# A change to a kernel

A Trainium2 kernel in raw Bass. Each change is traced through the code before it is run; then its result is given, and at the end why.

## The inputs

From the reference program:

~~~python
kernel_name = 'mk_sandwich_d1_jaxref_r4_44d4f3'
~~~

The reference program's inputs, by name, type and shape:

~~~text
L0_attn_hidden_states: float32 [2, 1024, 512]
L0_attn_Wq: float32 [512, 512]
L0_attn_bq: float32 [512]
L0_attn_Wk: float32 [512, 512]
L0_attn_bk: float32 [512]
L0_attn_Wv: float32 [512, 512]
L0_attn_bv: float32 [512]
L0_ffn_Wg: float32 [512, 8]
L0_ffn_W1: float32 [8, 512, 704]
L0_ffn_W3: float32 [8, 512, 704]
L0_ffn_W2: float32 [8, 704, 512]
L0_ffn_sw1: float32 [512, 704]
L0_ffn_sw3: float32 [512, 704]
L0_ffn_sw2: float32 [704, 512]
~~~

## The kernel

This version passes the check below. Parts that the changes do not touch are left out, as marked.

~~~python
from contextlib import ExitStack
import concourse.bass as bass
from concourse import mybir
ALU = mybir.AluOpType
ACT = mybir.ActivationFunctionType
AXX = mybir.AxisListType.X
F32 = mybir.dt.float32
F32R = mybir.dt.float32r
BF16 = mybir.dt.bfloat16
U32 = mybir.dt.uint32
P = 128
T = 2048
SEQ = 1024
D = 512
HEADS = 16
HD = 32
NB = 8
E = 8
H = 704
CAP = 256
TOP = 62
EPS = 1e-5
# ... lines 23 to 28 stand in the diff
class Slot:
    def __init__(self, sem):
        self.sem, self.count = sem, 0
    def next(self):
        self.count += 16
        return Mark(self.sem, self.count)
class Ring:
    def __init__(self, bufs, slots=None, first=()):
        self.bufs, self.n = bufs, -1
        self.busy = [list(first) for _ in bufs]
        self.slots = slots
    def take(self):
        self.n += 1
        i = self.n % len(self.bufs)
        free, self.busy[i] = self.busy[i], []
        return i, self.bufs[i], free
class Queues:
    def __init__(self, sems):
        self.q = {e: [] for e in ("pe", "dve", "act", "pool", "sp")}
        self.sem = sems
        self.count = {e: 0 for e in sems}
    def do(self, e, fn, after=(), mark=True):
        inc = None
        out = None
        if mark:
            self.count[e] += 1
            inc = (self.sem[e], 1)
            out = Mark(self.sem[e], self.count[e])
        self.q[e].append((tuple(after), fn, inc))
        return out
    def dma(self, e, slot, fn, after=()):
        m = slot.next()
        self.q[e].append((tuple(after), fn, (slot.sem, 16)))
        return m
    def emit(self, e, eng):
        reached = {}
        for after, fn, inc in self.q[e]:
            need = {}
            for m in after:
                if m is not None and m.count > need.get(id(m.sem), (0, None))[0]:
# ... lines 69 to 74 left out
            if inc is not None:
                ins.then_inc(inc[0], inc[1])
def sandwich(nc, x, wq, bq, wk, bk, wv, bv, wg, w1, w3, w2, s1, s3, s2, out):
    xf = x.rearrange("b t d -> (b t) d")
# ... lines 79 to 85 stand in the diff
    shd = nc.dram_tensor("scr_sh", (T, D), F32, kind="Internal").ap()
    xdd = nc.dram_tensor("scr_xd", (E * CAP, D), F32, kind="Internal").ap()
    h2d = nc.dram_tensor("scr_h2", (T // 2, D), F32, kind="Internal").ap()
    oed = nc.dram_tensor("scr_oe", (E * CAP, D), F32, kind="Internal").ap()
    qrows = qtok.rearrange("t (h d) -> (t h) d", d=HD)
    crows = ctxd.rearrange("t (h d) -> (t h) d", d=HD)
    with ExitStack() as top:
        sems = {e: top.enter_context(nc.semaphore(f"s_{e}")) for e in ("pe", "dve", "act", "pool")}
        Q = Queues(sems)
        do, dma = Q.do, Q.dma
        names = iter(range(1000))
        def slot():
# ... lines 98 to 105 stand in the diff
            if e == "act":
                return do(e, lambda g: g.activation(dst, src, ACT.Copy), after)
            return do(e, lambda g: g.tensor_copy(dst, src), after)
        def tt(dst, a, b, op, after, e="dve"):
            return do(e, lambda g: g.tensor_tensor(dst, a, b, op), after)
        def ts(dst, a, s1_, s2_, op0, op1, after, e="dve"):
            if op1 is None:
                return do(e, lambda g: g.tensor_scalar(dst, a, s1_, None, op0), after)
            return do(e, lambda g: g.tensor_scalar(dst, a, s1_, s2_, op0, op1), after)
        def act(dst, src, fn, after, **kw):
            return do("act", lambda g: g.activation(dst, src, fn, **kw), after)
        def red(dst, src, op, after):
            return do("dve", lambda g: g.tensor_reduce(dst, src, AXX, op), after)
        def mm(ps, a, b, start, stop, after=(), mark=False):
            return do("pe", lambda g: g.matmul(ps, a, b, start=start, stop=stop, skip_group_check=True),
                      after, mark=mark)
        def tr(ps, a, idn, after=(), mark=False):
            return do("pe", lambda g: g.transpose(ps, a, idn), after, mark=mark)
        def split(hi, lo, src, e_hi, after):
            a = copy(e_hi, hi, src, after)
# ... lines 126 to 132 stand in the diff
        wghl = sb(top, "wghl", [P, 4, 2, E], F32R)
        wt8 = sb(top, "wt8", [P, E])
        e256 = sb(top, "e256", [P, E])
        mhalf = sb(top, "mhalf", [P, 1])
        FG = sb(top, "FG", [P, 16], U32)
        GK = sb(top, "GK", [P, 16])
        GC = sb(top, "GC", [P, 16, HD])
# ... lines 140 to 144 left out
        STC = Ring([sb(top, f"STC{i}", [P, 16]) for i in range(4)])
        early = ExitStack()
        tri = sb(early, "tri", [P, P])
        sel = sb(early, "sel", [P, 4, 16])
        bqk = sb(early, "bqk", [P, 2, 4])
# ... lines 150 to 158 stand in the diff
        k0 = do("pool", lambda g: g.memset(mhalf[:, :], -0.5))
        m_half = k0
# ... lines 161 to 168 stand in the diff
        k0 = do("pool", lambda g: g.affine_select(out=sel[:, :, :], in_=sel[:, :, :], compare_op=ALU.is_ge, fill=0.0,
                                                  base=0, pattern=[[128, 4], [-32, 16]], channel_multiplier=1), [k0])
        m_sel = do("pool", lambda g: g.affine_select(out=sel[:, :, :], in_=sel[:, :, :], compare_op=ALU.is_ge,
                                                     fill=0.0, base=31, pattern=[[-128, 4], [32, 16]],
                                                     channel_multiplier=-1), [k0])
        for i in range(E):
            do("pool", lambda g, i=i: g.memset(wt8[:, i:i + 1], float(E - i)))
            m_e = do("pool", lambda g, i=i: g.memset(e256[:, i:i + 1], float(CAP * i)))
        m_cst = m_e
        NRM = [sb(early, f"NRM{b}", [16, SEQ]) for b in range(2)]
        TV = [sb(early, f"TV{b}", [16, 64]) for b in range(2)]
        TI = [sb(early, f"TI{b}", [16, 64], U32) for b in range(2)]
        IDF = [sb(early, f"IDF{b}", [16, 64]) for b in range(2)]
        FD = [sb(early, f"FD{b}", [16, 2, 64]) for b in range(2)]
        FS = [sb(early, f"FS{b}", [16, 2, 64]) for b in range(2)]
# ... lines 184 to 189 stand in the diff
        m_bias = Mark(cs.sem, 64)
        m_wg = []
        def load_bias():
            dma("sp", cs, lambda g: g.dma_start(bqk[:, 0, :], bq.rearrange("(c p) -> p c", p=P),
                                                allow_slow_non_contiguous=True))
            dma("sp", cs, lambda g: g.dma_start(bqk[:, 1, :], bk.rearrange("(c p) -> p c", p=P),
# ... lines 196 to 203 left out
        def product3(ps, lh, ll, rh, rl, start, stop, after=(), mark=False):
# ... lines 205 to 208 left out
        fence = []
# ... lines 210 to 232 left out
        QS = Ring(QS0, [slot() for _ in QS0])
        KS = Ring(KS0, [slot() for _ in KS0])
        VS = Ring(VS0, [slot() for _ in VS0])
        m_ig = {}
        gs_slots = [slot() for _ in range(4)]
        gm, m_gt = [], {}
# ... lines 239 to 245 left out
        heads, vq = {}, {}
        def load_head(n, after=()):
# ... lines 248 to 252 left out
            for part, l in enumerate((0, 1, 1)):
                mq = dma("sp", QS.slots[qi], lambda g, part=part, l=l: g.dma_start(
                    f(qb[32 * part:32 * part + 32, :]), qd[l, rows, toks]), qfree + list(after))
            for part, l in enumerate((0, 1, 0)):
                mk = dma("sp", KS.slots[ki], lambda g, part=part, l=l: g.dma_start(
                    f(kb[32 * part:32 * part + 32, :]), kd[l, rows, toks]), kfree + list(after))
            heads[n] = dict(qi=qi, q=qb, ki=ki, k=kb, mq=mq, mk=mk)
        def load_v(m, after=()):
            b, q4 = divmod(m, 4)
# ... lines 262 to 279 stand in the diff
            zt = r2[:, 4, :]
            WH = sb(st, "WH", [P, 4, 3 * D], F32R)
            WL = sb(st, "WL", [P, 4, 3 * D], F32R)
            wraw = Ring([rb[:, :, i * D:(i + 1) * D] for i in range(2)], [slot(), slot()])
            stt = Ring([sb(st, f"stt{i}", [P, 16]) for i in range(4)])
            hn = Ring([CXB[1], CXB[2], sb(st, "hn", [P, D])])
# ... lines 286 to 291 stand in the diff
            pj = Ring(banks[0:4])
            tp = Ring([banks[4], banks[5]])
            ps_n = wide[:, 0:512]
            qtp = Ring([wide[:, 512:1024]])
            xload = []
            def load_x(t):
                i, b, free = xr.take()
# ... lines 299 to 364 left out
            def proj_group(g4):
# ... lines 366 to 443 left out
                for j in range(4):
                    pi, pb, pfree = pj.take()
                    for k in range(4):
                        m_p = product3(pb[:, :], HTb[:, 0, k, j * P:(j + 1) * P], HTb[:, 1, k, j * P:(j + 1) * P],
                                       WH[:, k, 2 * D:3 * D], WL[:, k, 2 * D:3 * D], k == 0, k == 3,
# ... lines 449 to 467 stand in the diff
            def topk_round(b, r):
                N_, V_, I_ = NRM[b], TV[b], TI[b]
                prev = [tk[b]["m"]] if r else list(m_nrm[2 * b:2 * b + 2])
                v8 = V_[:, 8 * r:8 * r + 8]
                i8 = I_[:, 8 * r:8 * r + 8]
                a = do("dve", lambda g: g.max(v8, N_[:, :]), prev)
                b_ = do("dve", lambda g: g.max_index(i8, v8, N_[:, :]), [a])
                if r < 7:
                    b_ = do("dve", lambda g: g.match_replace(N_[:, :], v8, N_[:, :], -1.0), [a, b_])
                tk[b]["m"] = b_
# ... lines 478 to 542 left out
        def h_x1(t):
# ... lines 544 to 549 left out
            m_s = dma("sp", x1_slots[t % 4], lambda g: g.dma_start(x1d[t * P:(t + 1) * P, :], xb[:, :]),
# ... lines 551 to 554 left out
        def h_mean2(t):
            d = hs[t]
            d["m_r"] = norm_scale(loads[t][4][:, :], d["sb"], [d["m_x1"]])
        with ExitStack() as st:
# ... lines 559 to 591 stand in the diff
                a1 = copy("dve", GS[:, :, 32:64], G[:, r, :], gm[8 * b + 4:8 * b + 8] + begun + gs_busy)
                a2 = copy("dve", GS[:, :, 64:96], G[:, r, :], [])
                a3 = tt(GS[:, :, 0:32], G[:, r, :], f(GS[:, :, 32:64]), ALU.subtract, [a1])
                wi, wb, wfree = W_.take()
                for k in range(8):
                    m_t = tr(wb[0:96, k * P:(k + 1) * P], f(GS[:, k, :]), ident[:, :],
                             [a2, a3] + wfree + begun, mark=(k == 7))
                gs_busy[:] = [m_t]
                m_gt[b] = copy("act", GT[:, r, :].rearrange("p r (z t) -> p r z t", z=3)[:, :, 0:3:2, :],
                               wb[0:96, :].rearrange("p (r z t) -> p r z t", r=8, z=2), [m_t] + begun)
# ... lines 602 to 845 stand in the diff
                for i in (2 * m, 2 * m + 1):
                    b, g = divmod(i, 8)
                    sc.append(dma("pool", sc_slots[i % 2], lambda e, b=b, g=g, i=i: e.indirect_dma_start(
                        out=crows, out_offset=bass.IndirectOffsetOnAxis(ap=ISC[:, b, g:g + 1], axis=0),
                        in_=GC[:, i, :], in_offset=None,
                        bounds_check=T * HEADS - 1, oob_is_err=False),
# ... lines 852 to 904 stand in the diff
        early.close()
        with ExitStack() as st:
            XT = Ring([sb(st, f"XT{i}", [P, 2, 4, 512], F32R) for i in range(2)])
# ... lines 908 to 914 left out
            HH = sb(st, "HH", [P, 2, 6, 512], F32R)
            h2s = [slot() for _ in range(2)]
            SIL = Ring([sb(st, f"SIL{i}", [P, 512]) for i in range(2)], first=fence_ct)
# ... lines 918 to 993 left out
                def take(t, di, ps, m_p):
                    oi, ob, of = OUTR.take()
                    m_o = copy("act", ob[:, :], ps, [m_p] + of)
                    DN.busy[di].append(m_o)
                    dst = dst_of(t)
                    m_st = dma("sp", OUTR.slots[oi], lambda g: g.dma_start(dst, ob[:, :]), [m_o])
                    OUTR.busy[oi].append(m_st)
                    marks.append(m_st)
# ... lines 1002 to 1279 left out
                    def take(t, di, ps, m_p):
                        k_(t, di, ps, m_p)
                        if q == 0:
                            work()
# ... lines 1284 to 1290 left out
                    def take(t, di, ps, m_p):
                        combine(4 * g + t, ps, [m_p], lambda a: DN.busy[di].append(a))
                        if t % 2 == 1:
                            conclude(4 * g + t - 1)
                            conclude(4 * g + t)
                        if t < 2:
                            fetch(4 * g + t + 2, False)
                    down(4, hr, take)
        every = finals + stores + qkstore + qtstore + vstore + x1_marks + scat + m_sh + m_oe + h2_marks \
# ... lines 1300 to 1317 left out
def Q_last(Q, e):
    return Mark(Q.sem[e], Q.count[e])
# ... lines 1320 to 1333 left out
    for i, (shape, dtype) in enumerate(_OUTS):
# ... lines 1335 to 1340 left out
~~~

## The check

Each version is built for the chip and then run in the instruction-level simulator with its race detector on. The run must end, and the outputs must be finite and agree with the reference within bounds. A version can fail by a data race, a semaphore race, a deadlock, NaN or inf, wrong values, a read of memory that it has not written, or a refusal by the build. The simulator fills memory that was never written with NaN and refuses most reads of bytes that still belong to an earlier tile.

## Change 1, to the kernel above

~~~diff
--- before.py
+++ after.py
@@ -23,6 +23,7 @@
 SCALE = HD ** -0.5
 FAR = 4096.0
 FAR_ROW = 1048576.0
+VW = HD + 2
 class Mark:
     def __init__(self, sem, count):
         self.sem, self.count = sem, count
@@ -79,7 +80,7 @@
     outf = out.rearrange("b t d -> (b t) d")
     qd = nc.dram_tensor("scr_q", (2, D, T), F32, kind="Internal").ap()
     kd = nc.dram_tensor("scr_k", (2, D, T), F32, kind="Internal").ap()
-    vd = nc.dram_tensor("scr_v", (T, 2 * D), F32, kind="Internal").ap()
+    vd = nc.dram_tensor("scr_v", (T, HEADS * VW), F32, kind="Internal").ap()
     qtok = nc.dram_tensor("scr_qtok", (T, D), F32, kind="Internal").ap()
     ctxd = nc.dram_tensor("scr_ctx", (T, D), F32, kind="Internal").ap()
     x1d = nc.dram_tensor("scr_x1", (T, D), F32, kind="Internal").ap()
@@ -98,8 +99,10 @@
             return Slot(top.enter_context(nc.semaphore(f"d{next(names)}")))
         def sb(stack, name, shape, dt=F32):
             return stack.enter_context(nc.sbuf_tensor(name, shape, dt))
-        banks = [top.enter_context(nc.psum_tensor(f"bank{i}", [P, 512], F32)) for i in range(6)]
+        banks = [top.enter_context(nc.psum_tensor(f"bank{i}", [P, 512], F32)) for i in range(4)]
         wide = top.enter_context(nc.psum_tensor("wide", [P, 1024], F32))
+        wide2 = top.enter_context(nc.psum_tensor("wide2", [P, 1024], F32))
+        banks += [wide2[:, 0:512], wide2[:, 512:1024]]
         def f(ap):
             return ap.bitcast(F32)
         def copy(e, dst, src, after):
@@ -126,7 +129,6 @@
             b = tt(lo, src, f(hi), ALU.subtract, list(after) + [a])
             return [a, b]
         ident = sb(top, "ident", [P, P])
-        swap = sb(top, "swap", [P, P])
         trib = sb(top, "trib", [P, P], BF16)
         onesb = sb(top, "onesb", [P, P], BF16)
         wgs = sb(top, "wgs", [P, 4, E])
@@ -150,9 +152,9 @@
         bvb = sb(early, "bvb", [P, D])
         IG = sb(early, "IG", [P, 2, 8], U32)
         G = sb(early, "G", [P, 16, HD])
-        QS0 = [sb(early, f"QSe{i}", [96, SEQ], F32R) for i in range(2)]
-        KS0 = [sb(early, f"KSe{i}", [96, SEQ], F32R) for i in range(2)]
-        VS0 = [sb(early, "VSe", [P, 9, 2, 192], F32R)]
+        QS0 = [sb(early, f"QSe{i}", [97, SEQ], F32R) for i in range(2)]
+        KS0 = [sb(early, f"KSe{i}", [97, SEQ], F32R) for i in range(2)]
+        VS0 = [sb(early, "VSe", [P, 9, 4 * VW])]
         k0 = do("pool", lambda g: g.memset(ident[:, :], 0.0))
         m_id = do("pool", lambda g: g.affine_select(out=ident[:, :], in_=ident[:, :], compare_op=ALU.not_equal,
                                                     fill=1.0, base=0, pattern=[[-1, P]], channel_multiplier=1), [k0])
@@ -161,8 +163,6 @@
         k0 = do("pool", lambda g: g.memset(tri[:, :], 1.0))
         k0 = do("pool", lambda g: g.affine_select(out=tri[:, :], in_=tri[:, :], compare_op=ALU.is_ge,
                                                   fill=0.0, base=0, pattern=[[1, P]], channel_multiplier=-1), [k0])
-        do("pool", lambda g: g.tensor_copy(swap[:, 0:64], ident[:, 64:128]), [m_id])
-        m_swap = do("pool", lambda g: g.tensor_copy(swap[:, 64:128], ident[:, 0:64]), [m_id])
         m_tri = do("pool", lambda g: g.tensor_copy(trib[:, :], tri[:, :]), [k0])
         m_ones = do("pool", lambda g: g.memset(onesb[:, :], 1.0))
         k0 = do("pool", lambda g: g.memset(sel[:, :, :], 1.0))
@@ -184,6 +184,7 @@
         EQ = [sb(early, f"EQ{b}", [16, 2, 64]) for b in range(2)]
         RC = sb(early, "RC", [16, 2])
         zs = slot()
+        m_krow = [do("pool", lambda g, b=b: g.memset(f(b[96:97, :]), -1.0)) for b in KS0]
         m_rc = do("pool", lambda g: g.iota(RC[:, :], [[SEQ * HEADS, 2]], base=0, channel_multiplier=1,
                                            allow_small_or_imprecise_dtypes=True))
         cs = slot()
@@ -262,18 +263,12 @@
             vi, vb, vfree = VS.take()
             t0 = b * SEQ
             fr = vfree + list(after)
+            cols = slice(q4 * 4 * VW, (q4 + 1) * 4 * VW)
             s = VS.slots[vi]
-            def part(r, j, rows):
-                for a in range(2):
-                    v = f(vb[0:r, j, a, 64:192])
-                    w_ = vd[t0 + rows.start:t0 + rows.stop, q4 * 256 + a * 128:q4 * 256 + a * 128 + 128]
-                    if r == 128:
-                        w_ = w_.rearrange("(j p) c -> p j c", p=P)
-                    m = dma("sp", s, lambda g, v=v, w_=w_: g.dma_start(v, w_), fr)
-                return m
-            part(64, 0, slice(0, 64))
-            part(128, slice(1, 8), slice(64, 960))
-            mv = part(64, 8, slice(960, 1024))
+            dma("sp", s, lambda g: g.dma_start(vb[0:64, 0, :], vd[t0:t0 + 64, cols]), fr)
+            dma("sp", s, lambda g: g.dma_start(
+                vb[:, 1:8, :], vd[t0 + 64:t0 + 960, cols].rearrange("(j p) c -> p j c", p=P)), fr)
+            mv = dma("sp", s, lambda g: g.dma_start(vb[64:128, 8, :], vd[t0 + 960:t0 + SEQ, cols]), fr)
             vq[m] = dict(i=vi, v=vb, m=mv)
         with ExitStack() as st:
             xr = Ring([r2[:, i, :] for i in range(4)], [slot() for _ in range(4)])
@@ -286,6 +281,9 @@
             HT = Ring([sb(st, f"HT{i}", [P, 2, 4, 512], F32R) for i in range(2)])
             q32 = Ring(XXB[0:4])
             kv32 = Ring([XXB[4], CXB[0]])
+            vtr = Ring([sb(st, f"vt{i}", [P, HEADS, VW]) for i in range(2)], [slot(), slot()])
+            for b in vtr.bufs:
+                m_vone = do("pool", lambda g, b=b: g.memset(b[:, :, HD:VW], 1.0))
             hl = Ring([sb(st, f"hl{i}", [P, 2, 512], F32R) for i in range(4)], [slot() for _ in range(4)])
             sqr = Ring([sb(st, f"sq{i}", [P, 512]) for i in range(2)])
             qtr = Ring([sb(st, f"qt{i}", [P, 512]) for i in range(2)], [slot(), slot()])
@@ -449,19 +447,15 @@
                                        pfree + ready + m_w[2, 3], mark=(k == 3))
                     while late:
                         late.pop(0)()
-                    i32, vb, vfree = kv32.take()
-                    m_v = tt(vb[:, :], pb[:, :], bvb[:, :], ALU.add, [m_p, m_bias] + vfree)
+                    vi, vb, vfree = vtr.take()
+                    m_v = tt(vb[:, :, 0:HD], pb[:, :].rearrange("p (h d) -> p h d", d=HD),
+                             bvb[:, :].rearrange("p (h d) -> p h d", d=HD), ALU.add, [m_p, m_bias] + vfree)
                     pj.busy[pi].append(m_v)
                     topk_step(12 * g4 + 8 + j)
-                    li, lb, lfree = hl.take()
-                    l4 = lb[:, :, :].rearrange("p a b -> p (a b)").rearrange("p (h l d) -> p h l d", l=2, d=HD)
-                    s = split(l4[:, :, 0, :], l4[:, :, 1, :], vb[:, :].rearrange("p (h d) -> p h d", d=HD), "act",
-                              [m_v] + lfree)
-                    kv32.busy[i32] += s
                     dst = vd[tok + j * P:tok + (j + 1) * P, :]
-                    m_s = dma("sp", hl.slots[li], lambda g, dst=dst, lb=lb: g.dma_start(
-                        dst, f(lb[:, :, :]).rearrange("p l t -> p (l t)")), s)
-                    hl.busy[li].append(m_s)
+                    m_s = dma("sp", vtr.slots[vi], lambda g, dst=dst, vb=vb: g.dma_start(
+                        dst, vb[:, :, :].rearrange("p h d -> p (h d)")), [m_v, m_vone])
+                    vtr.busy[vi].append(m_s)
                     vstore.append(m_s)
                 HT.busy[hti].append(m_p)
             tk = [{} for _ in range(2)]
@@ -559,33 +553,29 @@
             def ring(name, n, shape, dt=F32, slots=False, first=fence_ps):
                 return Ring([sb(st, f"{name}{i}", shape, dt) for i in range(n)],
                             [slot() for _ in range(n)] if slots else None, first=first)
-            for r, shape in ((QS, [96, SEQ]), (KS, [96, SEQ]), (VS, [P, 9, 2, 192])):
-                for i in range(len(r.bufs), 2 if r is VS else 4):
-                    r.bufs.append(sb(st, f"late{next(names)}", shape, F32R))
+            for r, shape, n, dt in ((QS, [97, SEQ], 6, F32R), (KS, [97, SEQ], 6, F32R), (VS, [P, 9, 4 * VW], 2, F32)):
+                for i in range(len(r.bufs), n):
+                    r.bufs.append(sb(st, f"late{next(names)}", shape, dt))
                     r.busy.append(list(fence))
                     r.slots.append(slot())
-            PT = ring("PT", 4, [P, 2, 6, P], F32R)
-            PTG = ring("PTG", 3, [P, 2, 512], F32R)
-            PP = ring("PP", 4, [P, 2, 256])
-            ST = ring("ST", 6, [P, 4, 2, 2])
-            OS = ring("OS", 2, [P, 256])
-            OT = ring("OT", 2, [P, 4, HD])
+            row_slots = [slot() for _ in QS.bufs]
+            PT = ring("PT", 4, [P, 512])
+            PTG = ring("PTG", 3, [P, 512])
+            MX = ring("MX", 4, [P, NB])
+            MR = ring("MR", 4, [NB, P], F32R)
+            RS = ring("RS", 2, [P, NB])
             PG = ring("PG", 1, [P, SEQ], first=fence)
             SG = ring("SG", 2, [P, 4], first=fence)
             GS = sb(st, "GS", [P, 8, 96], F32R)
             GT = sb(st, "GT", [96, 16, 192], F32R)
-            CT = ring("CT", 8, [P, 2, P], slots=True, first=fence)
-            S_ = Ring(banks[0:2], first=fence_ps)
-            T_ = Ring(banks[2:4], first=fence_ps)
-            O_ = Ring(banks[4:6], first=fence_ps)
-            W_ = Ring([wide], first=fence_ps)
+            CT = ring("CT", 2, [P, NB, P], slots=True, first=fence)
+            W_ = Ring([wide, wide2], first=fence_ps)
+            ST_ = Ring(banks[0:2], first=fence_ps)
+            O_ = Ring(banks[2:4], first=fence_ps)
             begun = fence
-            for b in PT.bufs:
-                m_z = do("pool", lambda g, b=b: g.memset(f(b[:, :, 1, :]), 0.0), fence_ps)
-                m_z = do("pool", lambda g, b=b: g.memset(f(b[:, :, 4, :]), 0.0), fence_ps)
-            for b in VS.bufs:
-                m_z = do("pool", lambda g, b=b: g.memset(f(b[:, :, :, 0:64]), 0.0), begun)
-            m_zpt = m_z
+            m_krows = {i: m for i, m in enumerate(m_krow)}
+            for i in range(len(m_krow), len(KS.bufs)):
+                m_krows[i] = do("pool", lambda g, b=KS.bufs[i]: g.memset(f(b[96:97, :]), -1.0), begun)
             m_zgt = do("pool", lambda g: g.memset(f(GT[:, :, 64:128]), 0.0), fence)
             def stack_q(b):
                 r = slice(8 * b, 8 * b + 8)
@@ -602,244 +592,169 @@
                 W_.busy[wi].append(m_gt[b])
             gs_busy = []
             ct, ctx_stored, gp = {}, {}, {}
-            pairs = {}
-            def no(self):
-                pass
-            class Local:
-                def __init__(self, i, p, s):
-                    self.i, self.p, self.s = i, p, s
-                    self.n = 2 * i + s
-                def scores(self):
-                    n, p, s = self.n, self.p, self.s
-                    hd = heads[n]
-                    self.si, sbk, sfree = S_.take()
-                    if s == 0:
-                        sti, stb, stfree = ST.take()
-                        pairs[self.i, p] = dict(sti=sti, st=stb, stfree=stfree)
-                    self.g = pairs[self.i, p]
-                    stb, stfree = self.g["st"], self.g["stfree"]
-                    for a in range(2):
-                        i = 2 * p + a
-                        lo, hi = max(0, 128 * i - 64), min(SEQ, 128 * i + 192)
-                        c0 = a * 256 + (64 if i == 0 else 0)
-                        m_s = mm(sbk[:, c0:c0 + hi - lo], hd["q"][:, i * P:(i + 1) * P], hd["k"][:, lo:hi],
-                                 True, True, [hd["mq"], hd["mk"]] + sfree, mark=(a == 1))
-                    self.v = sbk[:, :].rearrange("p (a c) -> p a c", a=2)
-                    self.rng = [(64, 256) if p == 0 and a == 0 else (0, 192) if p == 3 and a == 1 else (0, 256)
-                                for a in range(2)]
-                    if p in (0, 3):
-                        for a in range(2):
-                            l, r = self.rng[a]
-                            m_x = red(stb[:, 0, a, s:s + 1], self.v[:, a, l:r], ALU.max, [m_s] + stfree)
-                    else:
-                        m_x = red(stb[:, 0, :, s], self.v, ALU.max, [m_s] + stfree)
-                    self.m_b = ts(stb[:, 1, :, s], stb[:, 0, :, s], -SCALE, None, ALU.mult, None, [m_x])
-                    if p == 3:
-                        QS.busy[hd["qi"]].append(m_s)
-                        KS.busy[hd["ki"]].append(m_s)
-                def exps(self):
-                    stb = self.g["st"]
-                    s = self.s
-                    self.pi, self.P, pfree = PP.take()
-                    for a in range(2):
-                        l, r = self.rng[a]
-                        self.m_e = act(self.P[:, a, l:r], self.v[:, a, l:r], ACT.Exp, [self.m_b] + pfree,
-                                       bias=stb[:, 1, a, s:s + 1], scale=SCALE, accum_out=stb[:, 2, a, s:s + 1])
-                    S_.busy[self.si].append(self.m_e)
-                def turn(self):
-                    p = self.p
-                    self.ti, tb, tfree = T_.take()
-                    self.pti, self.pt, ptfree = PT.take()
-                    self.rows = []
-                    for a in range(2):
-                        for half in range(2):
-                            l = half * 128
-                            r = l + 128
-                            if p == 0 and a == 0 and half == 0:
-                                l = 64
-                            if p == 3 and a == 1 and half == 1:
-                                r = 192
-                            k = 2 * a + half
-                            self.rows.append(r - l)
-                            m_t = tr(tb[0:r - l, k * P:(k + 1) * P], self.P[:, a, l:r], ident[:, :],
-                                     [self.m_e] + tfree, mark=(k == 3))
-                    PP.busy[self.pi].append(m_t)
-                    if p == 0:
-                        parts = [(64, 0, 1), (128, 1, 3), (128, 3, 4)]
-                    elif p == 3:
-                        parts = [(128, 0, 1), (128, 1, 3), (64, 3, 4)]
-                    else:
-                        parts = [(128, 0, 4)]
-                    self.parts = []
-                    for rows, k0, k1 in parts:
-                        src = tb[0:rows, k0 * P:k1 * P]
-                        dst = []
-                        for l in range(2):
-                            if k1 - k0 == 4:
-                                d = self.pt[0:rows, l, :, :].rearrange("p (a h) q -> p a h q", a=2)[:, :, 0:3:2, :]
-                            else:
-                                n = (0, 2, 3, 5)[k0]
-                                d = self.pt[0:rows, l, n:n + k1 - k0, :]
-                            dst.append(d)
-                        src = src.rearrange("p (a h q) -> p a h q", a=2, h=2) if k1 - k0 == 4 \
-                            else src.rearrange("p (k q) -> p k q", q=P)
-                        self.parts.append((src, dst[0], dst[1]))
-                    self.m_hi = turn_hi(self.parts, [m_t, m_zpt] + ptfree)
-                def rest(self):
-                    m_lo = turn_lo(self.parts, self.m_hi)
-                    T_.busy[self.ti].append(m_lo)
-                    self.m_pt = [self.m_hi, m_lo]
-                def values(self):
-                    n, p, s, g_ = self.n, self.p, self.s, self.g
-                    V = vq[n // 4]
-                    j = n % 4
-                    if s == 0:
-                        g_["oi"], g_["o"], g_["ofree"] = O_.take()
-                    ob = g_["o"]
-                    for t in (1, 0, 2):
-                        rows = self.rows[(0, 1, 3)[t]]
-                        for l in range(2):
-                            first = t == 1 and l == 0
-                            c0 = 128 * s
-                            c1 = c0 + 128 - 64 * s - 32 * l
-                            w = V["v"][0:rows, 2 * p + t, j // 2, c0:c1]
-                            m_o = mm(ob[0:c1 - c0, 0:256], w,
-                                     self.pt[0:rows, l, 2 * t:2 * t + 2, :], first and s == 0,
-                                     s == 1 and t == 2 and l == 1,
-                                     self.m_pt + [V["m"], m_zpt] + g_["ofree"], mark=(t == 2 and l == 1))
-                    PT.busy[self.pti].append(m_o)
-                    if s == 0:
-                        return
-                    self.oi, self.os, fr = OS.take()
-                    self.m_c = copy("act", self.os[:, :], ob[:, 0:256], [m_o] + fr)
-                def finish(self):
-                    if self.s == 0:
-                        return
-                    i, p, g_ = self.i, self.p, self.g
-                    stb, ob = g_["st"], g_["o"]
-                    for a in range(2):
-                        m_t = tr(ob[:, 256 + a * P:256 + (a + 1) * P], self.os[:, a * P:(a + 1) * P], swap[:, :],
-                                 [self.m_c, m_swap], mark=(a == 1))
-                    OS.busy[self.oi].append(m_t)
-                    m_r = do("dve", lambda g: g.reciprocal(stb[:, 3, :, :], stb[:, 2, :, :]), [self.m_e])
-                    oi, ot, otfree = OT.take()
-                    m_a = red(ot[:, :, :], ob[:, 256:512].rearrange("p (k v d) -> p k d v", v=2, d=HD), ALU.add,
-                              [m_t] + otfree)
-                    O_.busy[g_["oi"]].append(m_a)
-                    b, i8 = divmod(i, 8)
-                    if i % 2 == 0:
-                        ct[p] = CT.take()
-                    ci, cb, cfree = ct[p]
-                    c0 = 64 * (i % 2)
-                    m_f = tt(cb[:, :, c0:c0 + 64].rearrange("p a (s d) -> p a s d", s=2),
-                             ot[:, :, :].rearrange("p (a s) d -> p a s d", a=2),
-                             stb[:, 3, :, :].unsqueeze(3).broadcast_to([P, 2, 2, HD]), ALU.mult,
-                             [m_a, m_r] + cfree, e="pool")
-                    OT.busy[oi].append(m_f)
-                    ST.busy[g_["sti"]].append(m_f)
-                    if i % 2 == 1:
-                        r0 = b * SEQ + 256 * p
-                        h0 = (i8 // 2) * P
-                        m = dma("sp", CT.slots[ci], lambda g: g.dma_start(
-                            ctxd[r0:r0 + 256, h0:h0 + P].rearrange("(a p) c -> p a c", p=P), cb[:, :, :]), [m_f])
-                        CT.busy[ci].append(m)
-                        ctx_stored.setdefault(i // 2, []).append(m)
-            def turn_hi(parts, after):
-                for src, hi, lo in parts:
-                    a = copy("act", hi, src, after)
-                return a
-            def turn_lo(parts, m_hi):
-                for src, hi, lo in parts:
-                    b = tt(lo, src, f(hi), ALU.subtract, [m_hi])
-                return b
-            class GlobalScores:
-                def __init__(self, i):
-                    self.i = i
-                def scores(self):
-                    i = self.i
-                    self.wi, wb, wfree = W_.take()
-                    self.wb = wb
-                    pgi, pg, pgfree = PG.take()
-                    sgi, sg, sgfree = SG.take()
-                    gp[i] = dict(pgi=pgi, pg=pg, free=pgfree + sgfree, sgi=sgi, sg=sg)
-                    for c in range(2):
-                        for s in range(2):
-                            hd = heads[2 * i + s]
-                            m_s = mm(wb[:, c * 512:(c + 1) * 512], GT[:, i, 64 * s:64 * s + 128],
-                                     hd["k"][:, c * 512:(c + 1) * 512], s == 0, s == 1,
-                                     [hd["mk"], m_gt[i // 8], m_zgt] + wfree, mark=(c == 1))
-                            if c == 1:
-                                KS.busy[hd["ki"]].append(m_s)
-                    m_x = red(sg[:, 0:1], wb[:, :], ALU.max, [m_s] + gp[i]["free"])
-                    self.m_b = ts(sg[:, 1:2], sg[:, 0:1], -SCALE, None, ALU.mult, None, [m_x])
-                def exps(self):
-                    g_ = gp[self.i]
-                    sg = g_["sg"]
-                    g_["m_e"] = act(g_["pg"][:, :], self.wb[:, :], ACT.Exp, [self.m_b] + g_["free"],
-                                    bias=sg[:, 1:2], scale=SCALE, accum_out=sg[:, 2:3])
-                    W_.busy[self.wi].append(g_["m_e"])
-                turn = rest = values = finish = no
-            class GlobalValues:
-                def __init__(self, i, r):
-                    self.i, self.r = i, r
-                    self.tiles = [[0, 1, 2, 3], [4, 5, 6, 7], [8]][r]
-                scores = exps = no
-                def turn(self):
-                    g_ = gp[self.i]
-                    self.ti, tb, tfree = T_.take()
-                    self.pti, self.pt, ptfree = PTG.take()
-                    for k, t in enumerate(self.tiles):
-                        lo, hi = max(0, 128 * t - 64), min(SEQ, 128 * t + 64)
-                        m_t = tr(tb[0:hi - lo, k * P:(k + 1) * P], g_["pg"][:, lo:hi], ident[:, :],
-                                 [g_["m_e"]] + tfree, mark=(t == self.tiles[-1]))
-                    self.parts = [(tb[0:rows, l:r], self.pt[0:rows, 0, l:r], self.pt[0:rows, 1, l:r])
-                                  for rows, l, r in ([(64, 0, 128), (128, 128, 512)], [(128, 0, 512)],
-                                                     [(64, 0, 128)])[self.r]]
-                    if self.r == 2:
-                        PG.busy[g_["pgi"]].append(m_t)
-                    self.m_hi = turn_hi(self.parts, [m_t] + ptfree)
-                rest = Local.rest
-                def values(self):
-                    i, r = self.i, self.r
-                    g_ = gp[i]
-                    V = vq[i // 2]
-                    ofree = []
-                    if r == 0:
-                        g_["wi"], g_["w"], ofree = W_.take()
-                    w = g_["w"]
-                    for k, t in enumerate(self.tiles):
-                        rows = 64 if t in (0, 8) else 128
-                        m_o = mm(w[:, 0:256].rearrange("p (l q) -> p l q", l=2), V["v"][0:rows, t, i % 2, 64:192],
-                                 self.pt[0:rows, :, k * P:(k + 1) * P], t == 0, t == 8,
-                                 self.m_pt + [V["m"]] + ofree, mark=(k == len(self.tiles) - 1))
-                    PTG.busy[self.pti].append(m_o)
-                    if r < 2:
-                        return
-                    if i % 2 == 1:
-                        VS.busy[V["i"]].append(m_o)
-                    self.oi, self.os, fr = OS.take()
-                    os = self.os
-                    m_c = copy("act", os[:, 0:128], w[:, 128:256], [m_o] + fr)
-                    self.m_a = tt(os[:, 128:256], w[:, 0:128], os[:, 0:128], ALU.add, [m_c])
-                def finish(self):
-                    if self.r < 2:
-                        return
-                    i = self.i
-                    g_ = gp[i]
-                    w, sg = g_["w"], g_["sg"]
-                    m_t = tr(w[:, 512:640], self.os[:, 128:256], ident[:, :], [self.m_a], mark=True)
-                    OS.busy[self.oi].append(m_t)
-                    m_r = do("dve", lambda g: g.reciprocal(sg[:, 3:4], sg[:, 2:3]), [g_["m_e"]])
+            def row_max(n, u):
+                hd = heads[n]
+                wi, wb, wfree = W_.take()
+                if u == 0:
+                    hd["mi"], hd["mx"], hd["mfree"] = MX.take()
+                mx, mfree = hd["mx"], hd["mfree"]
+                for a in range(4):
+                    i = 4 * u + a
+                    lo, hi = max(0, 128 * i - 64), min(SEQ, 128 * i + 192)
+                    c0 = a * 256 + (64 if i == 0 else 0)
+                    m_s = mm(wb[:, c0:c0 + hi - lo], hd["q"][0:96, i * P:(i + 1) * P], hd["k"][0:96, lo:hi],
+                             True, True, [hd["mq"], hd["mk"]] + wfree, mark=(a == 3))
+                if u == 0:
+                    a1 = red(mx[:, 0:1], wb[:, 64:256], ALU.max, [m_s] + mfree)
+                    a2 = red(mx[:, 1:4], wb[:, 256:1024].rearrange("p (a c) -> p a c", a=3), ALU.max, [m_s])
+                else:
+                    a1 = red(mx[:, 4:7], wb[:, 0:768].rearrange("p (a c) -> p a c", a=3), ALU.max, [m_s])
+                    a2 = red(mx[:, 7:8], wb[:, 768:960], ALU.max, [m_s])
+                W_.busy[wi].append(a2)
+                hd["m_mx"] = a2
+            def row_shift(n):
+                hd = heads[n]
+                ti, tb, tfree = ST_.take()
+                m_t = tr(tb[0:NB, 0:P], hd["mx"][:, :], ident[:, :], [hd["m_mx"]] + tfree, mark=True)
+                MX.busy[hd["mi"]].append(m_t)
+                ri, rw, rfree = MR.take()
+                m_c = copy("act", rw[:, :], tb[0:NB, 0:P], [m_t] + rfree)
+                ST_.busy[ti].append(m_c)
+                qb = hd["q"]
+                hd["m_row"] = dma("sp", Rows[hd["qi"]], lambda g: g.dma_start(
+                    f(qb[96:97, :]).rearrange("o (b q) -> o b q", q=P), f(rw[:, :])), [m_c])
+                MR.busy[ri].append(hd["m_row"])
+            Rows = row_slots
+            def local_scores(n, c):
+                hd = heads[n]
+                si, sbk, sfree = ST_.take()
+                q, k = hd["q"], hd["k"]
+                after = [hd["mq"], hd["mk"], hd["m_row"], m_krows[hd["ki"]]] + sfree
+                if c < 3:
+                    parts = [(2 * c + 1, 0, 256), (2 * c + 2, 256, 512)]
+                else:
+                    parts = [(7, 0, 256), (0, 256, 384), (8, 384, 512)]
+                for t, c0, c1 in parts:
+                    k0 = 0 if t == 0 else SEQ - P if t == 8 else 128 * t - 64
+                    q0 = 0 if t == 0 else 128 * (t - 1)
+                    m_s = mm(sbk[:, c0:c1], k[0:97, k0:k0 + P], q[0:97, q0:q0 + c1 - c0], True, True, after,
+                             mark=(c1 == 512))
+                if c == 3:
+                    QS.busy[hd["qi"]].append(m_s)
+                    KS.busy[hd["ki"]].append(m_s)
+                pi, pt, pfree = PT.take()
+                m_e = act(pt[:, :], sbk[:, :], ACT.Exp, [m_s] + pfree, scale=SCALE)
+                ST_.busy[si].append(m_e)
+                hd["pt", c] = (pi, pt, m_e)
+            def local_values(n, c):
+                hd = heads[n]
+                V = vq[n // 4]
+                v0 = (n % 4) * VW
+                pi, pt, m_e = hd["pt", c]
+                if c == 0:
+                    hd["oi"], hd["o"], hd["ofree"] = O_.take()
+                ob = hd["o"]
+                after = [m_e, V["m"]] + hd["ofree"]
+                def add(i, t, rows, c0, first=False, mark=False):
+                    return mm(ob[:, i * VW:i * VW + HD + 1], pt[rows, c0:c0 + P], V["v"][rows, t, v0:v0 + HD + 1],
+                              first, mark, after, mark=mark)
+                every = slice(0, P)
+                if c < 3:
+                    add(2 * c, 2 * c + 1, every, 0, first=(c == 0))
+                    add(2 * c + 1, 2 * c + 1, every, 128)
+                    add(2 * c + 1, 2 * c + 2, every, 256)
+                    m_o = add(2 * c + 2, 2 * c + 2, every, 384, mark=True)
+                else:
+                    add(6, 7, every, 0)
+                    add(7, 7, every, 128)
+                    add(0, 0, slice(0, 64), 256)
+                    m_o = add(7, 8, slice(64, P), 384, mark=True)
+                PT.busy[pi].append(m_o)
+                if c == 3:
+                    hd["m_o"] = m_o
+            def local_finish(n):
+                hd = heads[n]
+                m, j = divmod(n, 4)
+                ob = hd["o"][:, 0:NB * VW].rearrange("p (a c) -> p a c", c=VW)
+                if j == 0:
+                    ct[m] = CT.take()
+                ci, cb, cfree = ct[m]
+                ri, rs, rfree = RS.take()
+                m_r = do("dve", lambda g: g.reciprocal(rs[:, :], ob[:, :, HD]), [hd["m_o"]] + rfree)
+                m_f = tt(cb[:, :, j * HD:(j + 1) * HD], ob[:, :, 0:HD],
+                         rs[:, :].unsqueeze(2).broadcast_to([P, NB, HD]), ALU.mult, [m_r] + cfree)
+                RS.busy[ri].append(m_f)
+                O_.busy[hd["oi"]].append(m_f)
+                if j == 3:
+                    b, q4 = divmod(m, 4)
+                    mk = dma("sp", CT.slots[ci], lambda g: g.dma_start(
+                        ctxd[b * SEQ:(b + 1) * SEQ, q4 * P:(q4 + 1) * P].rearrange("(a p) c -> p a c", p=P),
+                        cb[:, :, :]), [m_f])
+                    CT.busy[ci].append(mk)
+                    ctx_stored[m] = [mk]
+            def global_scores(i):
+                wi, wb, wfree = W_.take()
+                pgi, pg, pgfree = PG.take()
+                sgi, sg, sgfree = SG.take()
+                g_ = gp[i] = dict(pgi=pgi, pg=pg, sgi=sgi, sg=sg)
+                for c in range(2):
                     for s in range(2):
-                        rw = slice(64 * s, 64 * s + 64)
-                        m_a = red(GC[rw, i, :], w[rw, 512 + 64 * s:576 + 64 * s].rearrange("p (v d) -> p d v", v=2),
-                                  ALU.add, [m_t])
-                    W_.busy[g_["wi"]].append(m_a)
-                    m_f = ts(GC[:, i, :], GC[:, i, :], sg[:, 3:4], None, ALU.mult, None, [m_a, m_r])
-                    SG.busy[g_["sgi"]].append(m_f)
-                    g_["m_f"] = m_f
-                    if i % 2 == 1 and i > 1:
-                        scatter_rows(i // 2 - 1)
+                        hd = heads[2 * i + s]
+                        m_s = mm(wb[:, c * 512:(c + 1) * 512], GT[:, i, 64 * s:64 * s + 128],
+                                 hd["k"][0:96, c * 512:(c + 1) * 512], s == 0, s == 1,
+                                 [hd["mk"], m_gt[i // 8], m_zgt] + wfree, mark=(c == 1))
+                        if c == 1:
+                            KS.busy[hd["ki"]].append(m_s)
+                m_x = red(sg[:, 0:1], wb[:, :], ALU.max, [m_s] + sgfree)
+                m_b = ts(sg[:, 1:2], sg[:, 0:1], -SCALE, None, ALU.mult, None, [m_x])
+                g_["wi"], g_["w"], g_["m_b"], g_["pgfree"] = wi, wb, m_b, pgfree
+            def global_exp(i):
+                g_ = gp[i]
+                g_["m_e"] = act(g_["pg"][:, :], g_["w"][:, :], ACT.Exp, [g_["m_b"]] + g_["pgfree"],
+                                bias=g_["sg"][:, 1:2], scale=SCALE)
+                W_.busy[g_["wi"]].append(g_["m_e"])
+            TILES = ([0, 1, 2, 3], [4, 5, 6, 7], [8])
+            def global_turn(i, r):
+                g_ = gp[i]
+                ti, tb, tfree = ST_.take()
+                pi, pt, pfree = PTG.take()
+                n = len(TILES[r])
+                for k, t in enumerate(TILES[r]):
+                    k0 = 0 if t == 0 else SEQ - P if t == 8 else 128 * t - 64
+                    m_t = tr(tb[:, k * P:(k + 1) * P], g_["pg"][:, k0:k0 + P], ident[:, :],
+                             [g_["m_e"]] + tfree, mark=(k == n - 1))
+                if r == 2:
+                    PG.busy[g_["pgi"]].append(m_t)
+                m_c = copy("act", pt[:, 0:n * P], tb[:, 0:n * P], [m_t] + pfree)
+                ST_.busy[ti].append(m_c)
+                g_["pt", r] = (pi, pt, m_c)
+            def global_values(i, r):
+                g_ = gp[i]
+                V = vq[i // 2]
+                v0 = (i % 2) * 2 * VW
+                pi, pt, m_c = g_["pt", r]
+                w = heads[2 * i + 1]["o"][:, NB * VW:NB * VW + 2 * VW]
+                for k, t in enumerate(TILES[r]):
+                    rows = slice(0, 64) if t == 0 else slice(64, P) if t == 8 else slice(0, P)
+                    m_o = mm(w, pt[rows, k * P:(k + 1) * P], V["v"][rows, t, v0:v0 + 2 * VW], False, t == 8,
+                             [m_c, V["m"]], mark=(k == len(TILES[r]) - 1))
+                PTG.busy[pi].append(m_o)
+                g_["m_o"] = m_o
+                if r == 2 and i % 2 == 1:
+                    VS.busy[V["i"]].append(m_o)
+            def global_finish(i):
+                g_ = gp[i]
+                sg = g_["sg"]
+                w = heads[2 * i + 1]["o"][:, NB * VW:NB * VW + 2 * VW]
+                for s in range(2):
+                    rw = slice(64 * s, 64 * s + 64)
+                    c0 = s * VW
+                    m_r = do("dve", lambda g, rw=rw, c0=c0: g.reciprocal(sg[rw, 2:3], w[rw, c0 + HD:c0 + HD + 1]),
+                             [g_["m_o"]])
+                    m_f = ts(GC[rw, i, :], w[rw, c0:c0 + HD], sg[rw, 2:3], None, ALU.mult, None, [m_r])
+                SG.busy[g_["sgi"]].append(m_f)
+                O_.busy[heads[2 * i + 1]["oi"]].append(m_f)
+                g_["m_f"] = m_f
             sc_slots = [slot() for _ in range(2)]
             sc = []
             def scatter_rows(m):
@@ -852,53 +767,66 @@
                         ctx_stored[m] + [gp[i]["m_f"], m_ig[b]] + ([sc[i - 2]] if i >= 2 else [])))
                 if m % 4 == 3:
                     ctx_ready[m // 4] = sc[-2:]
-            units, hook = [], {}
-            for i in range(16):
-                hook[len(units)] = i
-                local = [Local(i, p, s) for p in range(4) for s in range(2)]
-                wide_ = [GlobalScores(i)] + [GlobalValues(i, r) for r in range(3)]
-                units += local[0:5] + [wide_[0], local[5], wide_[1], wide_[2], local[6], wide_[3], local[7]]
-            U = len(units)
             def rows_1():
                 wi, wb, wfree = W_.take()
                 W_.busy[wi].append(topk_rows(1, wb, wfree))
                 gather_q(1, begun)
-            chores = {4: lambda: stack_q(0), 28: rows_1, 52: lambda: stack_q(1)}
+            chores = {22: rows_1, 44: lambda: stack_q(1)}
+            for r in range(3, 8):
+                chores[4 * r - 9] = lambda r=r: topk_round(1, r)
             for b in busy13 + busy2:
                 b += begun
-            for u in range(U + 7):
-                if u == 136:
+            load_head(2)
+            load_head(3)
+            for n in range(2):
+                row_max(n, 0)
+                row_max(n, 1)
+                row_shift(n)
+            stack_q(0)
+            def slot_of(g):
+                i, k = divmod(g, 8)
+                if i < 16:
+                    if k == 0 and i < 14:
+                        load_head(2 * i + 4)
+                        load_head(2 * i + 5)
+                    if k == 2 and i % 2 == 0 and i < 14:
+                        load_v(i // 2 + 1)
+                    if k == 7 and 2 <= i < 8:
+                        (load_13 if i < 5 else load_2)(0, (i - 2) % 3)
+                    local_scores(g // 4, k % 4)
+                    if k in (0, 1, 3, 4) and i < 15:
+                        n, u = divmod((0, 1, None, 2, 3)[k], 2)
+                        row_max(2 * i + 2 + n, u)
+                    if k == 2:
+                        global_scores(i)
+                    if k in (3, 6) and i < 15:
+                        row_shift(2 * i + 2 + k // 6)
+                    if k >= 5:
+                        global_turn(i, k - 5)
+                if 0 <= g - 1 < 128:
+                    local_values((g - 1) // 4, (g - 1) % 4)
+                if k >= 6 and i < 16:
+                    global_values(i, k - 6)
+                if k == 0 and i > 0:
+                    global_values(i - 1, 2)
+                if k == 2 and i < 16:
+                    global_exp(i)
+                if k % 4 == 0 and g > 0:
+                    local_finish(g // 4 - 1)
+                if k == 0 and i > 0:
+                    global_finish(i - 1)
+                if k == 2 and i % 2 == 0 and i > 0 and i < 16:
+                    scatter_rows(i // 2 - 1)
+                if g == 76:
                     load_tile(0)
                     load_tile(1)
-                if u < U:
-                    if u in hook:
-                        i = hook[u]
-                        if i < 15:
-                            load_head(2 * i + 2)
-                            load_head(2 * i + 3)
-                    if u % 12 == 10 and 30 < u < 100:
-                        n = u // 12 - 2
-                        (load_13 if n < 3 else load_2)(0, n % 3)
-                    if u % 12 == 6 and (u // 12) % 2 == 0 and u // 24 + 1 < 8:
-                        load_v(u // 24 + 1)
-                    units[u].scores()
-                if u % 4 == 2 and 6 <= u < 26:
-                    topk_round(1, 3 + (u - 6) // 4)
-                if 0 <= u - 5 < U:
-                    units[u - 5].values()
-                if 0 <= u - 6 < U:
-                    units[u - 6].finish()
-                if 0 <= u - 1 < U:
-                    units[u - 1].exps()
-                if 0 <= u - 2 < U:
-                    units[u - 2].turn()
-                if 0 <= u - 3 < U:
-                    units[u - 3].rest()
-                if u >= 140 and u % 4 == 0 and (u - 140) // 4 < 12:
-                    t, what = divmod((u - 140) // 4, 3)
+                if g >= 78 and g % 4 == 0 and (g - 80) // 4 < 12:
+                    t, what = divmod((g - 80) // 4, 3)
                     (h_mean, h_x1, h_mean2)[what](t)
-                if u in chores:
-                    chores[u]()
+                if g in chores:
+                    chores[g]()
+            for g in range(129):
+                slot_of(g)
             scatter_rows(7)
             fence = [gp[15]["m_f"], Q_last(Q, "pe"), Q_last(Q, "act"), Q_last(Q, "dve"), Q_last(Q, "pool")]
             fence_ct = ctx_stored[7]
~~~

### Trace

1. The hunks, in order.
- `VW = HD + 2` = 34.
- `vd` becomes (T, 544).
- PSUM: `banks[0:4]`, `wide`, new `wide2`; `banks[4:6]` are the halves of `wide2`.
- `swap` and its two Pool copies go.
- `QS0`, `KS0` grow to 97 rows; `VS0` is F32 [P, 9, 136].
- `m_krow`: Pool memset of K row 96 to -1.
- `load_v`: three DMAs; tile 8 goes to partitions 64:128.
- `vtr` ring [P, 16, 34], columns 32:34 set to 1 (`m_vone`).
- The V projection writes `vtr` and stores it unsplit.
- Attention rings: QS, KS 6 deep; new PT, PTG, MX, MR, RS, CT; `W_` = wide, wide2; `ST_` = banks 0,1; `O_` = banks 2,3; `row_slots`.
- Classes replaced by `row_max`, `row_shift`, `local_*`, `global_*`.
- New schedule `slot_of(g)`, g = 0..128.

2. Space and shapes. PSUM is 4 + 2 + 2 = 8 banks. The SBUF total cannot be formed; lines are left out. `m_krow` starts at partition 96, a quadrant start, and DMAs write K rows 0:96 only. `load_v` issues three increments on one slot, `mv` being the last count. `vstore` waits `[m_v, m_vone]`; `m_vone` marks the second of two memsets on the Pool counter. Columns read from V are `v0:v0+33` and `v0:v0+68`, all inside the 136 loaded, all written.

3. Ring reuse of heads. Heads 0..3 take slots 0..3 (`take` increments n, now modulo 6). At i=0 heads 4, 5 take slots 4, 5; at g=8 heads 6, 7 take slots 0, 1. Their `busy` marks were appended at g=3, 7 (`local_scores` c=3) and g=2 (`global_scores`). Does the row-96 DMA of head 6 race head 0's reads of `q[0:97]`? It waits `m_c`, behind `m_t`, `m_mx`, and matmuls waiting `mq`, which waited `qfree`. The chain closes it. `Rows[qi]` has one DMA in flight per slot.

4. The row DMA. Destination `qb[96:97]` as [1, 8, 128], source `rw` [8, 128]: 1024 elements each, partitions on dim 0, element q of block b lands at column 128b+q, matching `mx[q, b]` transposed. Score plus (-1)·max gives s − max. MR is F32R, so the max is rounded, but the same shift enters numerator and ones-column denominator.

5. `local_scores`. All 512 columns are written for each c: c=3 gives 0:256, 256:384, 384:512. Tile 0 uses keys 0..127, queries 0..127; values use rows 0:64. Tile 8 uses keys 896..1023, queries 896..1023; rows 64:128 match `vb[64:128, 8]`. The unused rows (keys 64..127, keys 896..959) lie inside the windows of blocks 0 (0..192) and 7 (832..1024), so Exp stays at most about 1. No overflow arises.

6. Accumulation in `O_`. One `first` at c=0; per the Trainium skill, PSUM page, it clears the written bits of the bank, so later disjoint column groups overwrite on first touch and add after. Block 7 gets tiles 7, 8 at columns 238:271; global `w` is 272:340, disjoint, first touched at k=6 after the start at k=5. Each block receives two tiles: block 0 tiles 1, 0; block 6 tiles 6, 7. Column 33 of each block is never read (`ob[:, :, HD]`, `ob[:, :, 0:HD]`).

7. Row tiles in one bank. At c=3:
`add(0, 0, slice(0, 64), 256)`
`m_o = add(7, 8, slice(64, P), 384, mark=True)`
These are consecutive PE instructions, K=64, operands at partitions 0 and 64, so row tiles (0,0) and (64,0). Both write `ob`, one bank, all 128 partitions. Both carry the same `after`, and the first has no mark, so no semaphore lies between them. The Trainium skill, TensorE page, says matmuls in distinct row groups run concurrently; the PSUM page says two writes from different row tiles of one tiling mode into one bank and quadrant collide, and software must synchronise them. Disjoint columns (0:33, 238:271) do not help, as the rule is by bank. The removed code placed every 64-row operand at partition 0, so this pairing is new. It is first met at g=4, `local_values(0, 3)`, and recurs for each of 32 heads. This is an unguarded PSUM bank conflict.

8. The global path has the same tile at 64 but other neighbours. `global_values(i-1, 2)` directly follows the `add(7, 8, …)` at k=0: both at row 64, one row tile. Tile 0 at k=6 follows full-height matmuls of `local_values`.

9. DVE reads against PE writes in `O_`. At g=8: `local_finish(1)` waits `hd["m_o"]`, the `add(7, 8)` mark, and reads columns 0:272 of head 1's bank. The next PE instruction, `global_values(0, 2)`, writes columns 272:340 of that bank and waits only `[m_c, V["m"]]`, both earlier. `local_finish` does not wait `g_["m_o"]`; only `global_finish`, later on DVE, does. So the reciprocal may read the bank while the PE writes it: different bytes, same bank and quadrants. That is a second conflict, for every odd head. Even heads have no global write and are clean.

10. `O_` reuse. Head 3 takes bank of head 1 at g=13, after both `m_f` marks of g=8 were appended; head 2 takes head 0's bank at g=9, after g=4. Those waits are present.

11. `W_` ring per i: takes at k=0, 1, 2, 3, 4. `global_scores` takes at k=2, `global_exp` appends `m_e` in the same slot, before the retake at k=4. `row_max` appends `a2`, later on DVE than `a1`. Chores at g=22 and 44 append their own marks. `ST_` users append their ACT mark before the next take.

12. Small rings and names. `MX`: u=1 writes need `mfree`, implied by DVE having passed it at u=0. `hd["m_row"]` for head 2i+3 is set at k=6, needed at the next k=4; head 2i+2 at k=3, needed at next k=0. `load_v(m+1)` at g=16m+2 follows the `VS.busy` append at g=16m, and local reads precede that mark on the PE. `scatter_rows(m)` at i=2m+2 finds `ctx_stored[m]` and `m_f`. `load_tile(0)` at g=76 needs `ctx_ready[0]`, set at g=66. `rows_1` at g=22 follows round 7 at g=19; chores keys 3..19 do not clash. `reciprocal` and `ts` take one PSUM tensor input each. No wait cycle appears. The ACT accumulators are gone, and the sums come from the ones column.

13. Weighing. Values, initialisation and operand legality trace clean on the printed lines; SBUF room is unsummed. Two PSUM bank conflicts stand: the row-tile pair of step 7, unguarded on every schedule from g=4, and the DVE read against the PE write of step 9 from g=8. The forecast is a data race, met first at the two 64-row matmuls of `local_values` c=3.

Verdict before the run: it fails with a data race (chance of passing: 14 in 100).

### Result

The version failed with a data race.

~~~text
RaceCondition: Serialization hazard (Pool instruction with Q7 core 6 writing SBUF partitions 96-111 then Pool instruction with Q7 core 0 writing SBUF partitions 96-111): the earlier instruction is Pool instruction #31 and engine Pool is only synchronized with Pool instructions through #14 when the current instruction issues; two Q7 cores both reading, or both writing, the same 16 SBUF partitions at the same time can corrupt data and hang the Pool engine (seen on trn2 hardware). Make the Pool engine wait for the earlier instruction's completion before it issues the current one.
Earlier instruction:
I-1071 :  PL Memset out=[dt.float32@e256_set+7:[[8, 128], [1, 1]]] mode=Const constant=1155530752  update:S[s_pool]++1
Current instruction:
I-1072 :  PL Memset out=[dt.float32@KSe0_set+98304:[[1024, 1], [1, 1024]]] mode=Const constant=3212836864  update:S[s_pool]++1
~~~

## Trying a fix

No step of the trace names this. Instruction I-1071, Pool #31, is the last `e256` memset (i = 7). It covers all partitions, so Q7 core 6 writes 96-111. I-1072 is the new `m_krow` memset of `KSe0`: its operand starts at partition 96, so core 0 serves that partition. It has no `after`. Pool's last wait was for #14, the `k0` before `m_sel`, so core 0 may write those partitions beside core 6. The later 128-partition `vt` memsets have the converse hazard, and the late `m_krows` memsets bring the same core mapping. A repair can order every such pair or keep row 96 off the Q7 cores. Issuing both memset lists from VectorE removes the mapping at both places, including against left-out Pool work, while local scores still wait on their marks.

~~~diff
--- before.py
+++ after.py
@@ -185,5 +185,5 @@
         RC = sb(early, "RC", [16, 2])
         zs = slot()
-        m_krow = [do("pool", lambda g, b=b: g.memset(f(b[96:97, :]), -1.0)) for b in KS0]
+        m_krow = [do("dve", lambda g, b=b: g.memset(f(b[96:97, :]), -1.0)) for b in KS0]
         m_rc = do("pool", lambda g: g.iota(RC[:, :], [[SEQ * HEADS, 2]], base=0, channel_multiplier=1,
                                            allow_small_or_imprecise_dtypes=True))
@@ -576,5 +576,5 @@
             m_krows = {i: m for i, m in enumerate(m_krow)}
             for i in range(len(m_krow), len(KS.bufs)):
-                m_krows[i] = do("pool", lambda g, b=KS.bufs[i]: g.memset(f(b[96:97, :]), -1.0), begun)
+                m_krows[i] = do("dve", lambda g, b=KS.bufs[i]: g.memset(f(b[96:97, :]), -1.0), begun)
             m_zgt = do("pool", lambda g: g.memset(f(GT[:, :, 64:128]), 0.0), fence)
             def stack_q(b):
~~~

No Pool compute instruction printed in the change then starts at partition 96, so this hazard closes for the early and late buffers. Each memset keeps its wait list and returns a VectorE mark, which `local_scores` awaits. The fence marks precede the late memsets in queue order, so no cycle arises. No space changes. The row-tile pair of step 7 and the bank overlap of step 9 remain and may now show, as may a fault in left-out lines. Chance of passing: 54 in 100.

The patched version failed with a data race.

~~~text
PsumBankConflict: PSUM bank conflict (core 0): PE WRITE(bank2) and the earlier PE WRITE(bank2) both use PSUM bank 2, partitions 0-31, and nothing orders them: the earlier instruction is PE instruction #796 and engine PE is only synchronized with PE instructions through #778. PSUM collision: two Tensor Engine matmuls from different row tiles (stationary operands at SBUF partitions 0 and 64, tiling mode 64x128) write the same PSUM bank quadrant (partitions 0-127 and 0-127) without ordering. The PE array runs different row tiles of one tiling mode concurrently; on trn2 this is NRT error 1004 (PSUM_COLLISION) at 4 or more fp32 columns per matmul and silently wrong sums at 1-2 columns. Order the two with a semaphore wait, or put them on different banks. (neuron-cc's scheduler fences such pairs, in a pass concourse does not run; Tile serializes the accesses to each PSUM bank.)
[cut]
~~~

### A second try, on top of the first

The first fault is gone; it hid step 7's. PE #796 is the earlier write, and PE is synchronized only through #778. Bank2, with row tiles at partitions 0 and 64, fits an even head's `ob`: `add(0, 0, slice(0, 64), 256)` runs directly before `add(7, 8, ...)`, with no wait between. The message is cut after its advice. The first add must carry a mark and the second wait on it. That mark also orders the next `global_values` tile 8 behind the global tile 0, issued earlier. Step 9 names a sibling in the odd heads' bank: `local_finish` reads it after `hd["m_o"]` while `global_values(i - 1, 2)` writes it. The global values are queued before that read, so an odd head can wait on `gp[n // 2]["m_o"]`; even heads have no such write.

~~~diff
--- before.py
+++ after.py
@@ -656,7 +656,7 @@
                 ob = hd["o"]
                 after = [m_e, V["m"]] + hd["ofree"]
-                def add(i, t, rows, c0, first=False, mark=False):
+                def add(i, t, rows, c0, first=False, mark=False, also=()):
                     return mm(ob[:, i * VW:i * VW + HD + 1], pt[rows, c0:c0 + P], V["v"][rows, t, v0:v0 + HD + 1],
-                              first, mark, after, mark=mark)
+                              first, mark, after + list(also), mark=mark)
                 every = slice(0, P)
                 if c < 3:
@@ -668,6 +668,6 @@
                     add(6, 7, every, 0)
                     add(7, 7, every, 128)
-                    add(0, 0, slice(0, 64), 256)
-                    m_o = add(7, 8, slice(64, P), 384, mark=True)
+                    m_low = add(0, 0, slice(0, 64), 256, mark=True)
+                    m_o = add(7, 8, slice(64, P), 384, mark=True, also=[m_low])
                 PT.busy[pi].append(m_o)
                 if c == 3:
@@ -681,5 +681,6 @@
                 ci, cb, cfree = ct[m]
                 ri, rs, rfree = RS.take()
-                m_r = do("dve", lambda g: g.reciprocal(rs[:, :], ob[:, :, HD]), [hd["m_o"]] + rfree)
+                m_wide = [gp[n // 2]["m_o"]] if n % 2 else []
+                m_r = do("dve", lambda g: g.reciprocal(rs[:, :], ob[:, :, HD]), [hd["m_o"]] + m_wide + rfree)
                 m_f = tt(cb[:, :, j * HD:(j + 1) * HD], ob[:, :, 0:HD],
                          rs[:, :].unsqueeze(2).broadcast_to([P, NB, HD]), ALU.mult, [m_r] + cfree)
~~~

The wait orders the two row tiles for all 32 heads, and the mark adds one PE increment per head that `do` counts itself. The stop flag on block 0 there is harmless. The odd-head wait is on a mark already queued, whose inputs come from earlier DVE and ACT work, so no cycle forms. Space is unchanged. What remains is a fault in left-out lines, the fences above all, or wrong values not yet reached. Chance of passing: 70 in 100.

The patched version passed the check.

The run confirms the VectorE memsets and the wait between the two row tiles in the simulator; the patched version was not run on a chip. The odd-head wait was never tested alone: no printed part of a message names step 9's overlap. The patch cures the faults. It gives up the overlap of those two matmuls, Pool's filling of row 96 and an earlier normalisation of odd heads. No further place to mend shows in the printed lines.

## Why change 1 failed

The Trainium skill, GPSIMD page, says that consecutive Pool instructions are no barrier between cores. Before the change, the printed setup instructions started at partition 0, so each core kept its own 16 partitions. The message reports corruption and hangs seen on trn2, so a chip is at risk too. The second fault's rule, from the PSUM page, is that writes from different row tiles of one tiling mode into one bank and quadrant need software to order them.

The trace in hindsight. The verdict, a data race, was right, but the first fault was another: step 2 cleared `m_krow` on its start partition and disjoint rows without looking at its Pool neighbours. Step 13 is false in "met first at the two 64-row matmuls of `local_values` c=3": the first race is in the constant setup. Step 7 holds, as the second run stopped at its pair. Step 9's overlap appears in no printed part of a message; the patched version orders it too. SBUF room, left unsummed in step 2, is settled: the build succeeded. Step 12's `load_tile(0)` claim rested on left-out lines.

To carry over. When a change adds a Pool compute instruction, count its Q7 cores from the start partition of each operand, and compare them with those of the Pool instructions before and after it. Where two different cores both read or both write the same 16 partitions, even in different tensors, or one reads bytes that the other writes, check that the later instruction issues only after a wait or an explicit drain of the Pool engine that covers the earlier one's completion; or issue one of the two from an engine without Q7 cores, with the waits that its data needs.
